# A change to a kernel

A Trainium2 kernel in raw Bass. Each change is traced through the code before it is run; then its result is given, and at the end why.

## The inputs

The reference program's inputs, by name, type and shape:

~~~text
L0_attn_x: float32 [1, 4096, 256]
L0_attn_Wq: float32 [256, 256]
L0_attn_bq: float32 [256]
L0_attn_Wk: float32 [2, 256, 256]
L0_attn_bk: float32 [2, 256]
L0_attn_Wv: float32 [2, 256, 256]
L0_attn_bv: float32 [2, 256]
L0_attn_Wo: float32 [256, 256]
L0_attn_bo: float32 [256]
L0_attn_ln_g: float32 [256]
L0_attn_ln_b: float32 [256]
L0_ffn_gate_w: float32 [256, 8]
L0_ffn_bias: float32 [8]
L0_ffn_up_w: float32 [8, 256, 1024]
L0_ffn_up_b: float32 [8, 1024]
L0_ffn_down_w: float32 [8, 1024, 256]
L0_ffn_down_b: float32 [8, 256]
L0_ffn_sw_up: float32 [256, 1024]
L0_ffn_sb_up: float32 [1024]
L0_ffn_sw_down: float32 [1024, 256]
L0_ffn_sb_down: float32 [256]
L0_c: float32 [1, 256]
L0_wmod: float32 [256, 1536]
~~~

## The kernel

This version passes the check below. Parts that the changes do not touch are left out, as marked.

~~~python
# ... lines 1 to 3 stand in the diff
ALU = mybir.AluOpType
ACT = mybir.ActivationFunctionType
F32 = mybir.dt.float32
F32R = mybir.dt.float32r
BF16 = mybir.dt.bfloat16
U32 = mybir.dt.uint32
I32 = mybir.dt.int32
AX = mybir.AxisListType
P = 128
N, C = 4096, 256
NT = N // P
TG = 4
NG = NT // TG
CK = C // P
HEADS, D = 16, 16
KV = 2
E, TOPK = 8, 2
INNER = 4 * C
MK = INNER // P
TR = 2 * P
REG = N + TR
# ... lines 25 to 31 left out
EPS_LN, EPS = 1e-5, 1e-6
HALF = 512
SRAW = 229312 - 2 * CK * INNER * 4
class Map:
    def __init__(self, nc, start):
        self.nc, self.at = nc, start
# ... lines 38 to 45 left out
def adaln_block(nc, x, Wq, bq, Wk, bk, Wv, bv, Wo, bo, ln_g, ln_b, gate_w, gate_b, up_w, up_b,
# ... lines 47 to 49 left out
    sem = lambda name: ctx.enter_context(nc.semaphore(name))
# ... lines 51 to 57 left out
    def wait(eng, semaphore, value):
        eng.wait_ge(semaphore, value)
        if not isinstance(value, int):
            eng.sem_inc(waited, 1)
# ... lines 62 to 77 stand in the diff
    one_f = keep("one_f", [P, P], F32)
    x_at = keep.at
    X = keep("X", [P, NT, C], F32)
    mv1 = keep("mv1", [P, NT, 2], F32)
    rs1 = keep("rs1", [P, 4, NT], F32)
    gate_a = keep("gate_a", [P, C], F32)
    scale_b = keep("scale_b", [P, C], F32)
    shift_b = keep("shift_b", [P, C], F32)
    gate_fb = keep("gate_fb", [P, C], F32)
    bo_row = keep("bo_row", [P, C], F32)
    sbd_row = keep("sbd_row", [P, C], F32)
    idt = keep("idt", [P, NT], U32)
# ... lines 90 to 96 stand in the diff
    etab = keep("etab", [P, ETL], I32)
    ktab = keep("ktab", [P, ETL], I32)
    stab = keep("stab", [P, ETL], I32)
    rtab = keep("rtab", [P, ETL], I32)
    ntab = keep("ntab", [P, ETL], I32)
    vtab = keep("vtab", [P, ETL - FULL], I32)
    ubias = keep("ubias", [P, E * MK], F32)
    phase = keep.at
    att = Map(nc, phase)
    su = att("su", [P, 2, CK, INNER], F32R)
# ... lines 107 to 114 stand in the diff
    bq_col = att("bq_col", [P, CK], F32)
    tri = att("tri", [P, P], BF16)
    one_b = att("one_b", [P, P], BF16)
    q_at = att.at
# ... lines 119 to 150 left out
    gw_raw = b1("gw_raw", [P, CK, E], F32)
# ... lines 152 to 159 left out
    sq_a = Map(nc, SRAW)("sq_a", [P, TG, CK, HALF], F32)
    b2 = Map(nc, after_q)
    q5 = b2("q5", [P, CK, HALF], F32)
    sq_c = b2("sq_c", [P, CK, HALF], F32)
    nq = b2("nq", [P, 2, NG * TG * HEADS], F32)
    square_of = lambda g: (sq_a[:, 3], sq_a[:, 2], ksq[:], sq_c[:], sq_a[:, 0], sq_a[:, 1], sq_a[:, 2], sq_a[:, 3])[g]
    DONE = 3
    NQ = TG * HEADS
# ... lines 168 to 176 left out
    c_col = b1("c_col", [P, CK], F32)
    c_act = b1("c_act", [P, CK], F32)
    s_col = b1("s_col", [P, CK], F32)
# ... lines 180 to 186 stand in the diff
    x_in = [sem(f"x_in{g}") for g in range(5)]
    x_of = (0, 1, 2, 3, 3, 4, 4, 4)
    (consts, c_silu, c_spread, mod_mm, mod_ok, wt_mm, wa_ok, w_hi1, w_lo1, kb_mm, kb_ok, qb_mm, qb_ok, pool0,
# ... lines 190 to 201 left out
    later = lambda g, n: not isinstance(g, int) or g >= n
# ... lines 203 to 207 left out
    with ExitStack() as mem, nc.Block(no_gpsimd_drain=True) as block:
# ... lines 209 to 212 left out
        def _(sp):
# ... lines 214 to 217 left out
            sp.dma_start(X[:, 0:TG], x_v[:, 0:TG]).then_inc(x_in[0], 16)
            sp.dma_start(bk_row[:], bk.rearrange("k c -> (k c)").partition_broadcast(P)).then_inc(ld_b, 16)
            sp.dma_start(bq_col[:], bq.rearrange("(k p) -> p k", p=P)).then_inc(ld_b, 16)
            for g in (1, 2):
                sp.dma_start(X[:, TG * g:TG * g + TG], x_v[:, TG * g:TG * g + TG]).then_inc(x_in[x_of[g]], 16)
# ... lines 223 to 225 left out
            for g in (3, 4):
                sp.dma_start(X[:, TG * g:TG * g + TG], x_v[:, TG * g:TG * g + TG]).then_inc(x_in[x_of[g]], 16)
# ... lines 228 to 234 stand in the diff
                (gw_raw[:], gate_w.rearrange("(k p) e -> p k e", p=P)),
                (ub_raw[:], up_b.rearrange("e (m p) -> (e m) p", p=P)),
            ):
                sp.dma_start(dst, src).then_inc(ld_row, 16)
            for g in range(5, NG):
                sp.dma_start(X[:, TG * g:TG * g + TG], x_v[:, TG * g:TG * g + TG]).then_inc(x_in[x_of[g]], 16)
# ... lines 241 to 246 left out
        def _(pool):
            step = [0]
            def link(ins):
                step[0] += 1
                ins.then_inc(pool0, 1)
                pool.wait_ge(pool0, step[0])
# ... lines 253 to 263 left out
            for k in range(CK):
                ins = nc.gpsimd.affine_select(out=eye2[:, k], in_=eye2[:, k], compare_op=ALU.not_equal, fill=1.0,
                                              base=P * k, pattern=[[-1, C]], channel_multiplier=1)
            link(ins)
            nc.gpsimd.memset(expo[:, 0], 0.5)
            nc.gpsimd.memset(expo[:, 1], -0.5).then_inc(consts, 1)
# ... lines 270 to 276 stand in the diff
                                         base=0, pattern=[[-D, P // D]], channel_multiplier=1))
            link(nc.gpsimd.affine_select(out=heads[:], in_=heads[:], compare_op=ALU.is_ge, fill=0.0,
                                         base=D - 1, pattern=[[D, P // D]], channel_multiplier=-1))
            bl = blocks[:].rearrange("p (h d) -> p h d", d=D)
            link(nc.gpsimd.affine_select(out=bl, in_=one_f[:].rearrange("p (h d) -> p h d", d=D),
                                         compare_op=ALU.is_ge, fill=0.0,
                                         base=0, pattern=[[-D, P // D], [0, D]], channel_multiplier=1))
            link(nc.gpsimd.affine_select(out=bl, in_=bl, compare_op=ALU.is_ge, fill=0.0,
                                         base=D - 1, pattern=[[D, P // D], [0, D]], channel_multiplier=-1))
            link(nc.gpsimd.iota(idt[:], [[1, NT]], base=0, channel_multiplier=NT))
            link(nc.gpsimd.iota(idb[:, :, 0:1], [[1, NT], [0, 1]], base=BIG, channel_multiplier=NT,
                                allow_small_or_imprecise_dtypes=True))
            link(nc.gpsimd.iota(idb[:, :, 1:2], [[2, NT], [0, 1]], base=1, channel_multiplier=2 * NT,
                                allow_small_or_imprecise_dtypes=True))
            link(nc.gpsimd.iota(iota_e[:], [[1, E]], base=0, channel_multiplier=0,
                                allow_small_or_imprecise_dtypes=True))
            link(nc.gpsimd.iota(reg_e[:], [[REG, E]], base=0, channel_multiplier=0,
# ... lines 294 to 301 stand in the diff
                nc.gpsimd.tensor_tensor(wA[:, 3 + i], wA[:, 3 + i], eye2[:], ALU.add).then_inc(v_eye, 1)
            rstd(2)
# ... lines 304 to 327 left out
            def split(n):
# ... lines 329 to 335 left out
                nc.gpsimd.tensor_tensor(w[:, 1], src, f32(w[:, 0]), ALU.subtract).then_inc(sw_lo, 1)
# ... lines 337 to 345 left out
        def _(act):
# ... lines 347 to 451 left out
            nc.scalar.activation(q5[:], qT[:, :, 0:HALF], ACT.Identity, bias=expo[:, 0, 0:1]).then_inc(q_pre, 1)
# ... lines 453 to 464 left out
        def _(pe):
# ... lines 466 to 557 left out
            def output():
                pe.wait_ge(row_cp, 1)
                weight(5, 0).then_inc(wo_mm, 1)
                pe.wait_ge(ld_row, 16 * N_ROW)
                pe.wait_ge(v_raw, 2)
                nc.tensor.transpose(psG[:, 2, 0:E * MK], ub_raw[:], ident[0:E * MK, 0:E * MK]).then_inc(ub_mm, 1)
# ... lines 564 to 645 left out
        def _(dve):
            def statistics(g):
                dve.wait_ge(x_in[x_of[g]], 16 * x_of.count(x_of[g]))
                for n in range(TG * g, TG * g + TG):
                    nc.vector.bn_stats(bn0[:, n], X[:, n]).then_inc(x_stat, 1)
# ... lines 651 to 667 left out
            nc.vector.tensor_copy(c_rows[:], c_act[:].unsqueeze(2).broadcast_to([P, CK, P])).then_inc(c_spread, 1)
# ... lines 669 to 674 left out
            nc.vector.tensor_copy(sa_rows[:], psG[:, 0, 0:CK].unsqueeze(2).broadcast_to([P, CK, P])).then_inc(mod_ok, 1)
# ... lines 676 to 699 left out
            def body(g, more):
# ... lines 701 to 705 left out
                def reduce(t):
                    dve.wait_ge(k_sq, TG * g + t + 1)
                    nc.vector.tensor_reduce(kss[:, t], ksq[:, t % 2].rearrange("p (h d) -> p h d", d=D),
                                            AX.X, ALU.add).then_inc(k_red, 1)
                n = [0]
                def link(ins):
                    n[0] += 1
                    ins.then_inc(k_inv, 1)
                    dve.wait_ge(k_inv, INVERSE * g + n[0])
# ... lines 715 to 718 left out
                if not g:
# ... lines 720 to 724 left out
                    dve.wait_ge(ld_row, 16 * N_ROW)
# ... lines 726 to 773 left out
            def chain(ins):
# ... lines 775 to 778 left out
            nc.vector.tensor_copy(nq[:, 0, 0:NQ], psT[:, 1, 0:NQ]).then_inc(nm_ev, 1)
# ... lines 780 to 803 left out
            nc.vector.tensor_copy(nq[:, 0, NQ:DONE * NQ], psT[:, 1, NQ:DONE * NQ]).then_inc(nm_ev, 1)
    oz = b2("oz", [P, TG, C], F32)
    bn2 = b2("bn2", [P, 2, TG, 6], F32)
    mv2 = b2("mv2", [P, 2, TG, 2], F32)
# ... lines 808 to 814 stand in the diff
    ghi = b2("ghi", [P, 3, HALF], F32R)
    glo = b2("glo", [P, 3, HALF], F32R)
# ... lines 817 to 837 stand in the diff
    ntl = b2("ntl", [P, E], F32)
    used = b2("used", [P, E], F32)
# ... lines 840 to 848 left out
    tcmp = gej[:].rearrange("p j e -> p (j e)")[:, 0:E * NT // 2].rearrange("p (e t) -> p e t", e=E)
    tabf = b2("tabf", [P, 4, ETL], F32)
    pari = b2("pari", [P, ETL], I32)
    cap = b2("cap", [P, E], F32)
# ... lines 853 to 876 left out
    def load_rows(sp, row, u):
        sp.dma_start(hin[:, u], hs[bass.ds(row, TR), 0:C].rearrange("(h p) c -> p h c", p=P)).then_inc(h_in[u], 16)
    def load_tails(sp, row, u):
        sp.dma_start(meta[:, u], hs[bass.ds(row, TR), C:ROW].rearrange("(h p) c -> p h c", p=P)).then_inc(m_in[u], 16)
    up_v = up_w.rearrange("e (k p) n -> e p k n", p=P)
    down_v = down_w.rearrange("e (k p) n -> e p k n", p=P)
    def weights(sp, e):
        sp.dma_start(raw_up[:], up_v[bass.ds(e, 1)].rearrange("a p k n -> p (a k) n")).then_inc(up_in, 16)
        sp.dma_start(raw_dn[:], down_v[bass.ds(e, 1)].rearrange("a p k n -> p (a k) n")).then_inc(dn_in, 16)
    def split_hi(act, n, s, which=(0, 1), halves=(0, 1)):
# ... lines 887 to 893 left out
    def split_lo(dve, n, s, which=(0, 1), halves=(0, 1)):
        for i in which:
            src = (raw_up, raw_dn)[i][:].rearrange("p k n -> p (k n)")
            hi, lo = [(wup, wdn)[i][s][:, a].rearrange("p k n -> p (k n)") for a in range(2)]
            for h in halves:
                at = slice(h * W // 2, (h + 1) * W // 2)
                dve.wait_ge(w_hi, 4 * n + 2 * i + h + 1)
                ins = nc.vector.tensor_tensor(lo[:, at], src[:, at], f32(hi[:, at]), ALU.subtract)
            if halves[-1] == 1:
# ... lines 903 to 912 stand in the diff
        body(1, 1, True, True)
        body(2, 0, True, True)
# ... lines 915 to 919 left out
    PASSES = ((0, 0), (0, 1), (1, 0))
    psY = ctx.enter_context(nc.psum_tensor("psY", [P, 2, HALF], F32))
    with ExitStack() as mem, nc.Block(no_gpsimd_drain=True) as block:
        psU = mem.enter_context(nc.psum_tensor("psU", [P, 2, HALF], F32))
# ... lines 924 to 930 stand in the diff
        def _(pe):
            def body(g, q, att_on, ffn_on):
                f, r = g - 1, 1 - q
                first = isinstance(g, int) and g == 0
# ... lines 935 to 950 left out
                def outs(h):
                    if not h:
                        pe.wait_ge(q_pre, g + 1)
                    if later(g, 1):
                        pe.wait_ge(th_lo, 2 * g) if h else pe.wait_ge(x_ev, 2 * g - 1)
# ... lines 956 to 961 left out
                def turn_z(k):
                    pe.wait_ge(zo_ok, TG * g + TG)
                    if later(g, 1):
                        pe.wait_ge(th_lo, 2 * g - 1 + k)
# ... lines 966 to 968 left out
                def attend(h):
                    if not h:
                        pe.wait_ge(o_ev, 2 * g + 1)
                        pe.wait_ge(tz_lo, 2 * g + 2)
# ... lines 973 to 980 left out
                    mm.then_inc(a_mm, 1)
                def turn_h(k):
                    pe.wait_ge(h2_ok, TG * g + TG)
                    pe.wait_ge(x_ev, 2 * g + 2)
                    for t in range(TG):
                        mm = nc.tensor.transpose(psZ[:, k, t * P:(t + 1) * P], h2[:, q, t, k * P:(k + 1) * P], ident[:])
                    mm.then_inc(th_mm, 1)
                def gate():
                    pe.wait_ge(th_lo, 2 * f + 2)
                    if later(f, 1):
                        pe.wait_ge(u_g, MK * f)
                    else:
# ... lines 993 to 1001 stand in the diff
                    wait(pe, gt_cp, f + 1)
# ... lines 1003 to 1010 stand in the diff
                    nc.tensor.matmul(psM[:, RANK:RANK + TG * E], tri[:], ohb[:].rearrange("p t e -> p (t e)"),
                                     start=True, stop=False, skip_group_check=True)
# ... lines 1013 to 1020 left out
                    mm.then_inc(rt_mm, 1)
                def up(m):
                    if later(f, 1) or m >= 2:
                        pe.wait_ge(u_g, MK * f + m - 1)
                    if m == 0:
                        pe.wait_ge(th_lo, 2 * f + 2)
# ... lines 1027 to 1065 left out
                if isinstance(g, int) and g == 1:
                    pe.wait_ge(gt_ev, 1)
# ... lines 1068 to 1103 left out
        def _(act):
            def body(g, q, att_on, ffn_on):
# ... lines 1106 to 1109 left out
                def gelu(m):
# ... lines 1111 to 1113 left out
                    nc.scalar.activation(gf[:, m % 2], psU[:, m % 2], ACT.Gelu, bias=sbu[:, m:m + 1]).then_inc(u_g, 1)
# ... lines 1115 to 1118 left out
                def query(n, o):
                    act.wait_ge(q_mm, CK * n + o + 1)
                    nc.scalar.activation(qT[:, o, HALF * n:HALF * n + HALF], (psU, psY)[n - LATER][:, o], ACT.Silu,
                                         bias=bq_col[:, o:o + 1]).then_inc(q_silu, 1)
                def square(n):
                    act.wait_ge(q_silu, CK * n + CK)
# ... lines 1125 to 1135 stand in the diff
                            split_hi(act, 0, 0, (0,), (m - 5,))
# ... lines 1137 to 1143 stand in the diff
                if first:
                    query(LATER, 0)
                if att_on:
# ... lines 1147 to 1172 left out
        def _(dve):
            def body(g, q, att_on, ffn_on):
                f, r = g - 1, 1 - q
                def tile(t):
                    return X[:, bass.ds(TG * g + t, 1), :].rearrange("p a c -> p (a c)")
                def norm_read(lo, hi):
# ... lines 1179 to 1187 stand in the diff
                    inv = nq[:, 1, bass.ds(NQ * g + 2 * h * HEADS, 2 * HEADS)].unsqueeze(2).broadcast_to([P, 2 * HEADS, D])
                    nc.vector.tensor_tensor(oz[:, 2 * h:2 * h + 2].rearrange("p t (h d) -> p (t h) d", d=D),
                                            out_bank[h].rearrange("p (h d) -> p h d", d=D), inv, ALU.mult
                                            ).then_inc(o_ev, 1)
                def out_stats(h):
                    wait(dve, o_ev, 2 * g + h + 1)
                    for t in (2 * h, 2 * h + 1):
                        nc.vector.bn_stats(bn2[:, 0, t], oz[:, t]).then_inc(self2, 1)
# ... lines 1196 to 1198 left out
                def out_norm():
                    dve.wait_ge(rstd2, 2 * g + 1)
                    for t in range(TG):
                        nc.vector.tensor_scalar(oz[:, t], oz[:, t], mv2[:, 0, t, 0:1], rs2[:, 0, 1, t:t + 1],
                                                ALU.subtract, ALU.mult).then_inc(zo_ok, 1)
                def low_z(k):
                    dve.wait_ge(tz_hi, 2 * g + k + 1)
                    nc.vector.tensor_tensor(zT[:, 1, k], psZ[:, k], f32(zT[:, 0, k]), ALU.subtract).then_inc(tz_lo, 1)
                def x_read(h):
                    dve.wait_ge(a_mm, 2 * g + h + 1)
                    dve.wait_ge(xb_ok, 16 * g + 16)
                    pair = X[:, bass.ds(TG * g + 2 * h, 2), :].rearrange("p t c -> p (t c)")
                    nc.vector.tensor_tensor(pair, sum_bank[h], pair, ALU.add).then_inc(x_ev, 1)
                    wait(dve, x_ev, 2 * g + h + 1)
                    for t in (2 * h, 2 * h + 1):
                        nc.vector.bn_stats(bn2[:, 1, t], tile(t)).then_inc(self2, 1)
# ... lines 1215 to 1224 stand in the diff
                def x_norm():
                    dve.wait_ge(rstd2, 2 * g + 2)
                    if later(g, 2):
                        dve.wait_ge(th_mm, 2 * g - 2)
                        dve.wait_ge(scat, 16 * TG * TOPK * (g - 1))
                    for t in range(TG):
                        wait(dve, z2_ok, TG * g + t + 1)
                        nc.vector.scalar_tensor_tensor(h2[:, q, t, 0:C], z2[:, t], rs2[:, 1, 1, t:t + 1], shift_b[:],
                                                       ALU.mult, ALU.add).then_inc(h2_ok, 1)
                def low_h(k):
                    dve.wait_ge(th_hi, 2 * g + k + 1)
                    nc.vector.tensor_tensor(h2T[:, q, 1, k], psZ[:, k], f32(h2T[:, q, 0, k]), ALU.subtract
                                            ).then_inc(th_lo, 1)
                def low_g(m):
                    if ffn_on:
                        dve.wait_ge(u_hi, MK * f + m + 1)
                        nc.vector.tensor_tensor(glo[:, m % 3], gf[:, m % 2], f32(ghi[:, m % 3]), ALU.subtract
                                                ).then_inc(u_lo, 1)
                ROUTE = 20
                n = [0]
# ... lines 1245 to 1304 stand in the diff
                    dve.wait_ge(d_mm, MK * f + MK)
                    if later(f, 1):
                        dve.wait_ge(sh_st, 16 * f)
                    for h in range(2):
                        nc.vector.scalar_tensor_tensor(sh[:, 2 * h:2 * h + 2],
                                                       psY[:, h].rearrange("p (t c) -> p t c", c=C), 0.1,
                                                       sbd_row[:].unsqueeze(1).broadcast_to([P, 2, C]),
                                                       ALU.mult, ALU.add).then_inc(sh_ev, 1)
                if not att_on:
# ... lines 1314 to 1320 stand in the diff
                    place()
                    low_g(1)
                    low_g(2)
                    dve.wait_ge(rt_dve, ROUTE * NG)
# ... lines 1325 to 1332 left out
                    low_g(6)
                    table_slots()
                    low_g(7)
# ... lines 1336 to 1380 stand in the diff
                ins.then_inc(rq_ok, 1)
                dve.wait_ge(rq_ok, nn[0])
            tn = [0]
            def link(ins):
                tn[0] += 1
                ins.then_inc(tb_d, 1)
                dve.wait_ge(tb_d, tn[0])
# ... lines 1388 to 1394 stand in the diff
                link(nc.vector.tensor_tensor(gecm[:], io_t[:].unsqueeze(2).broadcast_to([P, ETL, E]), per_tile(tend[:]),
                                             ALU.is_ge))
                last = gecm[:, :, 0:E - 1]
# ... lines 1398 to 1404 stand in the diff
                link(nc.vector.tensor_reduce(nxt[:], tsel[:], AX.X, ALU.add))
                link(nc.vector.scalar_tensor_tensor(nxt[:], nxt[:], float(E), nxt[:], ALU.is_lt, ALU.mult))
                link(nc.vector.tensor_tensor(nxt[:], nxt[:], used[:], ALU.mult))
# ... lines 1408 to 1415 left out
            def table_spans():
                last = gecm[:, :, 0:E - 1]
                link(nc.vector.tensor_scalar(jump[:], ntl[:], -float(TR), float(REG), ALU.mult, ALU.add))
# ... lines 1419 to 1425 stand in the diff
                last = gecm[:, :, 0:E - 1]
                link(nc.vector.tensor_tensor(gej[:, :, 0:E - 1], last, per_tile(dcap[:, 0:E - 1]), ALU.mult))
                link(nc.vector.tensor_reduce(tabf[:, 1], gej[:, :, 0:E - 1], AX.X, ALU.add))
                link(nc.vector.scalar_tensor_tensor(tabf[:, 1], tabf[:, 1], cap[:, 0:1], nomf[:], ALU.add, ALU.min))
# ... lines 1430 to 1442 left out
            pf_ok = sem("pf_ok")
            staggered(dve, body)
        @block.gpsimd
        def _(pool):
            def body(g, q, att_on, ffn_on):
                f, r = g - 1, 1 - q
                def rstd(i):
# ... lines 1450 to 1452 left out
                    nc.gpsimd.tensor_tensor(rs2[:, i, 1], rs2[:, i, 0], expo[:, 1, 0:TG], ALU.pow).then_inc(rstd2, 1)
                def bias(g):
                    xg = X[:, bass.ds(TG * g, TG), :]
                    pool.dma_start(xg, bo_row[:].unsqueeze(1).broadcast_to([P, TG, C]), accum_op=ALU.add
                                   ).then_inc(xb_ok, 16)
                def scatter():
                    if isinstance(f, int) and f == 0:
                        pool.wait_ge(pad_st, 16 * E)
                    wait(pool, pos_ok, f + 1)
# ... lines 1462 to 1478 stand in the diff
                n[0] += 1
                ins.then_inc(tb_pool, 1)
                wait(pool, tb_pool, n[0])
            link(nc.gpsimd.iota(io_t[:], [[1, ETL]], base=0, channel_multiplier=0,
                                allow_small_or_imprecise_dtypes=True))
            link(nc.gpsimd.iota(io_k[:], [[0, E], [TR, NT // 2]], base=0, channel_multiplier=0,
                                allow_small_or_imprecise_dtypes=True))
# ... lines 1486 to 1495 left out
        def _(sp):
            sp.wait_ge(tb_c, 1)
            for e in range(E):
                sp.dma_start(hs[e * REG:e * REG + TR, :].rearrange("(h p) c -> p h c", p=P),
                             prow[:].unsqueeze(1).broadcast_to([P, 2, ROW])).then_inc(pad_st, 16)
# ... lines 1501 to 1503 left out
            for f in range(NG - 1):
                sp.wait_ge(sh_ev, 2 * f + 2)
                sp.dma_start(shd_v[:, bass.ds(TG * f, TG), :], sh[:]).then_inc(sh_st, 16)
                sp.wait_ge(x_ev, 2 * f + 2)
                sp.dma_start(xr_v[:, bass.ds(TG * f, TG), :], X[:, bass.ds(TG * f, TG), :]).then_inc(x_st, 16)
            sp.wait_ge(x_ev, 2 * NG)
            sp.dma_start(xr_v[:, TG * (NG - 1):NT, :], X[:, TG * (NG - 1):NT, :]).then_inc(x_st, 16)
# ... lines 1511 to 1514 left out
            sp.wait_ge(scat, 16 * TG * TOPK * NG)
# ... lines 1516 to 1540 left out
    MC = MK // 2
    def tiles(eng, body, last=None):
# ... lines 1543 to 1563 left out
    with ExitStack() as mem, nc.Block(no_gpsimd_drain=True) as block:
        psU = mem.enter_context(nc.psum_tensor("psUp", [P, MC, HALF], F32))
# ... lines 1566 to 1568 left out
        def _(sp):
# ... lines 1570 to 1597 left out
            sp.dma_start(shd_v[:, TG * (NG - 1):NT, :], sh[:]).then_inc(sh_st, 16)
            sp.dma_start(dbias[:], down_b.partition_broadcast(P)).then_inc(db_in, 16)
# ... lines 1600 to 1665 left out
        def _(act):
# ... lines 1667 to 1678 left out
            def chunk(j, u, e, c):
# ... lines 1680 to 1682 left out
                for m in range(2):
                    nc.scalar.activation(gu[:, c % 2, m], psU[:, c, m * TR:(m + 1) * TR], ACT.Gelu,
                                         bias=ubias[:, bass.ds(e * MK + 2 * c + m, 1)]).then_inc(eu_g, 1)
# ... lines 1686 to 1701 left out
            def last(j):
# ... lines 1703 to 1723 left out
        def _(dve):
# ... lines 1725 to 1731 left out
            def low(j, u):
                dve.wait_ge(ht_hi, j + 1)
                nc.vector.tensor_tensor(eT[:, u, 1].rearrange("p k n -> p (k n)"), psH[:],
                                        f32(eT[:, u, 0].rearrange("p k n -> p (k n)")), ALU.subtract).then_inc(ht_lo, 1)
            def low_g(j, u, c):
                dve.wait_ge(eu_hi, MC * j + c + 1)
                nc.vector.tensor_tensor(gTl[:, u, 2 * c:2 * c + 2], gu[:, c % 2],
                                        f32(gTh[:, u, 2 * c:2 * c + 2]), ALU.subtract).then_inc(eu_lo, 1)
            def targets(j, u, i):
# ... lines 1741 to 1744 left out
                tok, half, hi = [meta[:, u, :, n:n + 1].rearrange("p h a -> p (h a)") for n in (E + 1, E + 2, E + 3)]
                nc.vector.scalar_tensor_tensor(own[:], hi, nomf[:, bass.ds(j, 1)], hi, ALU.is_ge, ALU.mult).then_inc(ix_c, 1)
# ... lines 1747 to 1750 left out
                nc.vector.scalar_tensor_tensor(widx[:, u], sec[:], float(BIG), half, ALU.mult, ALU.add).then_inc(ix_ok, 1)
                nc.vector.scalar_tensor_tensor(oidx[:, u], sec[:], -float(BIG), tok, ALU.mult, ALU.add).then_inc(ix_ok, 1)
            def result(j, u, e):
# ... lines 1754 to 1756 left out
                nc.vector.tensor_tensor(yc[:], psE[:, u].rearrange("p (h c) -> p h c", c=C),
                                        dbias[:, bass.ds(e, 1), :].broadcast_to([P, 2, C]), ALU.add).then_inc(ey_ev, 1)
# ... lines 1759 to 1797 left out
            def last(j):
# ... lines 1799 to 1836 left out
        def _(pool):
# ... lines 1838 to 1851 left out
            def body(j, u, more, i):
# ... lines 1853 to 1855 left out
                for h in range(2):
                    first = bass.IndirectOffsetOnAxis(ap=widx[:, u, h:h + 1], axis=0)
# ... lines 1858 to 1869 left out
            def last(j):
# ... lines 1871 to 1873 left out
            nc.gpsimd.iota(iota_h[:], [[P, 2]], base=0, channel_multiplier=1,
                           allow_small_or_imprecise_dtypes=True).then_inc(io_ok, 1)
# ... lines 1876 to 1899 left out
~~~

## The check

Each version is built for the chip and then run in the instruction-level simulator with its race detector on. The run must end, and the outputs must be finite and agree with the reference within bounds. A version can fail by a data race, a semaphore race, a deadlock, NaN or inf, wrong values, a read of memory that it has not written, or a refusal by the build. The simulator fills memory that was never written with NaN and refuses most reads of bytes that still belong to an earlier tile. The race detector takes semaphore waits and drains, with what follows from them, as order. Queue order serves between TensorE's matmuls and transposes, except in the row-tile case below; on another engine it does not order a compute instruction's write after an earlier compute instruction's read, whatever the distance. It also counts as data races, when nothing orders them, two engines on one PSUM bank and 32-partition quadrant, reads included; two matmuls from different row tiles of one tiling mode into one bank and quadrant; and two Pool instructions in which different Q7 cores both read or both write the same 16 partitions, the cores being counted from each operand's start partition. A wait on an engine's compute instruction covers its earlier compute instructions. Most reads of SBUF or PSUM bytes last written under another tensor's name are refused, padding included.

## Change 1, to the kernel above

~~~diff
--- before.py
+++ after.py
@@ -1,3 +1,4 @@
+import math
 from contextlib import ExitStack
 import concourse.bass as bass
 from concourse import mybir
@@ -62,16 +63,18 @@
     def inverse_guess(link, y, x, t):
         link(nc.vector.tensor_scalar(t.bitcast(I32), x.bitcast(I32), 1, None, ALU.logical_shift_right))
         link(nc.vector.tensor_scalar(y.bitcast(I32), t.bitcast(I32), -1.0, float(0x5F3759DF), ALU.mult, ALU.add))
-    def inverse_step(link, y, x, t, n):
+    def inverse_slope(link, y, x, t):
         link(nc.vector.tensor_tensor(t, y, y, ALU.mult))
         link(nc.vector.scalar_tensor_tensor(t, x, -0.5, t, ALU.mult, ALU.mult))
+    def inverse_move(link, y, t, n):
         if n == 2:
             link(nc.vector.scalar_tensor_tensor(t, y, -EPS, t, ALU.mult, ALU.add))
         link(nc.vector.scalar_tensor_tensor(y, t, 1.5, y, ALU.add, ALU.mult))
     def inverse_norm(link, y, x, t):
         inverse_guess(link, y, x, t)
         for n in range(3):
-            inverse_step(link, y, x, t, n)
+            inverse_slope(link, y, x, t)
+            inverse_move(link, y, t, n)
     INVERSE = 12
     keep = Map(nc, -(-nc.sbuf_base // 64) * 64)
     ident = keep("ident", [P, P], F32)
@@ -90,7 +93,8 @@
     idb = keep("idb", [P, NT, 2], F32)
     rowf = keep("rowf", [P, ETL], F32)
     nomf = keep("nomf", [P, ETL], F32)
-    run = keep("run", [P, E], F32)
+    runs = keep("runs", [P, 2, E], F32)
+    run = runs[:, 0]
     expo = keep("expo", [P, 2, 128], F32)
     iota_e = keep("iota_e", [P, E], F32)
     reg_e = keep("reg_e", [P, E], F32)
@@ -107,8 +111,8 @@
     sd = att("sd", [P, 2, MK, C], F32R)
     wo_at = att.at
     wo = att("wo", [P, 2, CK, C], F32R)
-    gw = att("gw", [P, 2, CK, E], F32R)
-    gb_row = att("gb_row", [P, E], F32)
+    gw = att("gw", [P, CK, 2, E], F32R)
+    gb_col = att("gb_col", [P, 1], F32)
     sbu = att("sbu", [P, MK], F32)
     state = att("state", [P, CK, P], F32)
     heads = att("heads", [P, P // D], F32)
@@ -180,7 +184,7 @@
     sa_col = b1("sa_col", [P, CK], F32)
     sa_rows = b1("sa_rows", [P, CK, P], F32)
     assert b1.at <= SRAW, (b1.at, SRAW)
-    N_ROW = 9
+    N_ROW = 10
     ld_c, ld_ma, ld_mb, ld_b, ld_row, ld_sh, ld_v = [sem(n) for n in (
         "ld_c", "ld_ma", "ld_mb", "ld_b", "ld_row", "ld_sh", "ld_v")]
     ld_w = [sem(f"ld_w{i}") for i in range(3)]
@@ -228,7 +232,8 @@
             for dst, src in (
                 (bv_row[:], bv.rearrange("k c -> (k c)").partition_broadcast(P)),
                 (bo_row[:], bo.partition_broadcast(P)), (sbd_row[:], sb_down.partition_broadcast(P)),
-                (gb_row[:], gate_b.partition_broadcast(P)),
+                (gb_col[0:E], gate_b.rearrange("(e a) -> e a", a=1)),
+                (gb_col[E:2 * E], gate_b.rearrange("(e a) -> e a", a=1)),
                 (lng_col[:], ln_g.rearrange("(k p) -> p k", p=P)),
                 (lnb_col[:], ln_b.rearrange("(k p) -> p k", p=P)),
                 (sbu[:], sb_up.rearrange("(k p) -> p k", p=P)),
@@ -270,7 +275,8 @@
             rstd(0)
             nc.gpsimd.memset(one_b[:], 1.0)
             link(nc.gpsimd.memset(one_f[:], 1.0))
-            nc.gpsimd.memset(run[:], 0.0)
+            nc.gpsimd.memset(run, 0.0)
+            nc.gpsimd.iota(runs[:, 1], [[REG, E]], base=0, channel_multiplier=0, allow_small_or_imprecise_dtypes=True)
             link(nc.gpsimd.affine_select(out=tri[:], in_=one_b[:], compare_op=ALU.is_gt, fill=0.0, base=0,
                                          pattern=[[1, P]], channel_multiplier=-1))
             link(nc.gpsimd.affine_select(out=heads[:], in_=one_f[:, :P // D], compare_op=ALU.is_ge, fill=0.0,
@@ -294,8 +300,9 @@
                                 allow_small_or_imprecise_dtypes=True))
             rstd(1)
             pool.wait_ge(ld_row, 16 * N_ROW)
-            link(nc.gpsimd.tensor_copy(gw[:, 0], gw_raw[:]))
-            nc.gpsimd.tensor_tensor(gw[:, 1], gw_raw[:], f32(gw[:, 0]), ALU.subtract)
+            link(nc.gpsimd.tensor_copy(gw[:, :, 0], gw_raw[:]))
+            nc.gpsimd.tensor_tensor(gw[:, :, 1], gw_raw[:], f32(gw[:, :, 0]), ALU.subtract)
+            nc.gpsimd.tensor_scalar(gb_col[0:2 * E], gb_col[0:2 * E], 0.5, None, ALU.mult)
             nc.gpsimd.tensor_scalar(sbd_row[:], sbd_row[:], 0.1, None, ALU.mult)
             for i in range(KV):
                 pool.wait_ge(v_raw, i + 1)
@@ -808,7 +815,7 @@
     rs2 = b2("rs2", [P, 2, 2, TG], F32)
     zT = b2("zT", [P, 2, CK, HALF], F32R)
     z2 = b2("z2", [P, TG, C], F32)
-    lgT = z2[0:E, 0:HALF // C].rearrange("e a c -> e (a c)")
+    lgT = z2[0:2 * E, 0:HALF // C].rearrange("e a c -> e (a c)")
     assert b2.at <= late_at, (b2.at, late_at)
     b2 = Map(nc, late_at)
     gf = b2("gf", [P, 2, HALF], F32)
@@ -817,21 +824,24 @@
     assert b2.at >= late_end, (b2.at, late_end)
     h2 = b2("h2", [P, 2, TG, ROW], F32)
     lg = b2("lg", [P, TG, E], F32)
-    sc = b2("sc", [P, TG, E], F32)
+    ex = b2("ex", [P, TOPK, TG], F32)
+    sc = b2("sc", [P, TOPK, TG], F32)
+    inv_e = b2("inv_e", [P, TOPK, TG], F32)
     h2T = b2("h2T", [P, 2, 2, CK, HALF], F32R)
     sh = b2("sh", [P, TG, C], F32)
     mx = b2("mx", [P, TG, E], F32)
     ix = b2("ix", [P, TG, E], U32)
-    ixf = b2("ixf", [P, TG, TOPK], F32)
+    ixf = b2("ixf", [P, TOPK, TG], F32)
     oh = b2("oh", [P, TOPK, TG, E], F32)
     ohb = b2("ohb", [P, TG, E], BF16)
     rk = b2("rk", [P, TG, E], F32)
-    rk2 = b2("rk2", [P, TG, E], F32)
-    pf = b2("pf", [P, TG, TOPK], F32)
-    post = b2("post", [P, 2, TG, TOPK], U32)
+    rk2 = b2("rk2", [P, TOPK, TG, E], F32)
+    pf = b2("pf", [P, TOPK, TG], F32)
+    post = b2("post", [P, 2, TOPK, TG], U32)
+    sg = b2("sg", [P, TOPK, TG], F32)
     dn = b2("dn", [P, 2, TG], F32)
-    wt = b2("wt", [P, TG, TOPK], F32)
-    wd = b2("wd", [P, 2, TG, E], F32)
+    wt = b2("wt", [P, TOPK, TG], F32)
+    wd = b2("wd", [P, TOPK, TG, E], F32)
     io_t = b2("io_t", [P, ETL], F32)
     io_v = b2("io_v", [P, ETL - FULL], F32)
     io_k = b2("io_k", [P, E, NT // 2], F32)
@@ -903,10 +913,10 @@
                 ins.then_inc(w_ok, 1)
     names = ("o_mm", "o_ev", "stat2", "self2", "rse2",
              "rstd2", "zo_ok", "tz_mm", "tz_hi", "tz_lo", "xb_ok", "a_mm", "x_ev", "z2_ok", "h2_set", "h2_ok",
-             "th_mm", "th_hi", "th_lo", "gt_row", "gt_cp", "gt_mm", "gt_ev", "gt_sc", "rt_dve", "rt_oh", "rt_mm", "pos_ok",
+             "th_mm", "th_hi", "th_lo", "gt_row", "gt_cp", "gt_mm", "gt_ev", "mx_ok", "ex_ok", "sg_ok", "rt_dve", "rt_oh", "rt_mm", "pos_ok",
              "scat", "u_mm", "u_g", "u_hi", "u_lo", "d_mm", "sh_ev", "sh_st", "x_st", "zero_st")
     (o_mm, o_ev, stat2, self2, rse2, rstd2, zo_ok, tz_mm, tz_hi,
-     tz_lo, xb_ok, a_mm, x_ev, z2_ok, h2_set, h2_ok, th_mm, th_hi, th_lo, gt_row, gt_cp, gt_mm, gt_ev, gt_sc, rt_dve, rt_oh,
+     tz_lo, xb_ok, a_mm, x_ev, z2_ok, h2_set, h2_ok, th_mm, th_hi, th_lo, gt_row, gt_cp, gt_mm, gt_ev, mx_ok, ex_ok, sg_ok, rt_dve, rt_oh,
      rt_mm, pos_ok, scat, u_mm, u_g, u_hi, u_lo, d_mm, sh_ev, sh_st, x_st, zero_st) = [sem(n) for n in names]
     def staggered(eng, body):
         body(0, 0, True, False)
@@ -924,7 +934,7 @@
         psZ = mem.enter_context(nc.psum_tensor("psZ", [P, 2, HALF], F32))
         psO = mem.enter_context(nc.psum_tensor("psO", [P, HALF], F32))
         psM = mem.enter_context(nc.psum_tensor("psM", [P, HALF], F32))
-        GATE, RANK, TOTAL = 64, 96, 128
+        GATE, RANK, TOTAL = 64, 128, 160
         out_bank = (psO[:], psZ[:, 0])
         sum_bank = (psO[:], psZ[:, 1])
         @block.tensor
@@ -993,9 +1003,9 @@
                         pe.wait_ge(q_silu, CK * NG)
                     n = 0
                     for k in range(CK):
-                        for a, b in PASSES:
-                            mm = nc.tensor.matmul(psU[0:E, 1], gw[:, b, k], h2T[:, r, a, k],
-                                                  start=(n == 0), stop=(n == 5))
+                        for a in range(2):
+                            mm = nc.tensor.matmul(psU[0:2 * E, 1], gw[:, k].rearrange("p b e -> p (b e)"), h2T[:, r, a, k],
+                                                  start=(n == 0), stop=(n == 2 * CK - 1))
                             n += 1
                     mm.then_inc(gt_row, 1)
                 def turn_gate():
@@ -1003,8 +1013,8 @@
                     if isinstance(f, int) and f == 0:
                         pe.wait_ge(nm_ev, 2)
                     for t in range(TG):
-                        mm = nc.tensor.transpose(psM[:, GATE + t * E:GATE + (t + 1) * E],
-                                                 lgT[:, t * P:(t + 1) * P], ident[0:E, 0:E])
+                        mm = nc.tensor.transpose(psM[:, GATE + t * 2 * E:GATE + (t + 1) * 2 * E],
+                                                 lgT[:, t * P:(t + 1) * P], ident[0:2 * E, 0:2 * E])
                     mm.then_inc(gt_mm, 1)
                 def rank():
                     pe.wait_ge(rt_oh, f + 1)
@@ -1125,11 +1135,7 @@
                     nc.scalar.activation(square_of(n), qT[:, :, HALF * n:HALF * n + HALF], ACT.Square,
                                          bias=expo[:, 0, 0:1]).then_inc(sq_ok, 1)
                 first = isinstance(g, int) and g == 0
-                def score():
-                    act.wait_ge(gt_ev, f + 1)
-                    nc.scalar.activation(sc[:], lg[:], ACT.Sigmoid).then_inc(gt_sc, 1)
                 if not att_on:
-                    score()
                     for m in range(MK):
                         gelu(m)
                         if m in (5, 6):
@@ -1137,7 +1143,6 @@
                     return
                 if ffn_on:
                     gelu(0)
-                    score()
                     gelu(1)
                     gelu(2)
                     gelu(3)
@@ -1179,9 +1184,15 @@
                     dve.wait_ge(nm_mm, hi)
                     nc.vector.tensor_copy(nq[:, 0, lo * NQ:hi * NQ], psM[:, lo * NQ:hi * NQ]).then_inc(nm_ev, 1)
                     dve.wait_ge(nm_ev, 3)
-                def norms_inverse(lo, hi):
+                def norms_guess(lo, hi):
                     at = slice(lo * NQ, hi * NQ)
-                    inverse_norm(chain, nq[:, 1, at], nq[:, 0, at], oz[:].rearrange("p t c -> p (t c)")[:, at])
+                    inverse_guess(chain, nq[:, 1, at], nq[:, 0, at], spare[lo][:, 0:(hi - lo) * NQ])
+                def norms_slope(lo, hi):
+                    at = slice(lo * NQ, hi * NQ)
+                    inverse_slope(chain, nq[:, 1, at], nq[:, 0, at], spare[lo][:, 0:(hi - lo) * NQ])
+                def norms_move(n, lo, hi):
+                    at = slice(lo * NQ, hi * NQ)
+                    inverse_move(chain, nq[:, 1, at], spare[lo][:, 0:(hi - lo) * NQ], n)
                 first = isinstance(g, int) and g == 0
                 def out_read(h):
                     dve.wait_ge(o_mm, 2 * g + h + 1)
@@ -1215,10 +1226,10 @@
                     for t in (2 * h, 2 * h + 1):
                         wait(dve, self2, 8 * g + TG + t + 1)
                         nc.vector.bn_aggr(mv2[:, 1, t], bn2[:, 1, t]).then_inc(stat2, 1)
-                def x_mean():
-                    if later(g, 1):
+                def x_mean(h):
+                    if later(g, 1) and not h:
                         dve.wait_ge(h2_ok, TG * g)
-                    for t in range(TG):
+                    for t in (2 * h, 2 * h + 1):
                         wait(dve, stat2, 8 * g + TG + t + 1)
                         nc.vector.scalar_tensor_tensor(z2[:, t], tile(t), mv2[:, 1, t, 0:1], scale_b[:],
                                                        ALU.subtract, ALU.mult).then_inc(z2_ok, 1)
@@ -1245,60 +1256,66 @@
                 def step(ins):
                     n[0] += 1
                     ins.then_inc(rt_dve, 1)
+                def settled():
                     wait(dve, rt_dve, ROUTE * f + n[0])
                 def gate_copy():
                     dve.wait_ge(gt_row, f + 1)
                     dve.wait_ge(h2_ok, TG * f + TG)
-                    nc.vector.tensor_copy(lgT, psU[0:E, 1]).then_inc(gt_cp, 1)
+                    nc.vector.tensor_scalar(lgT, psU[0:2 * E, 1], gb_col[0:2 * E, 0:1], None, ALU.add).then_inc(gt_cp, 1)
                 def gate_read():
                     dve.wait_ge(gt_mm, f + 1)
-                    nc.vector.tensor_tensor(lg[:], psM[:, GATE:GATE + TG * E].rearrange("p (t e) -> p t e", e=E),
-                                            gb_row[:].unsqueeze(1).broadcast_to([P, TG, E]), ALU.add
-                                            ).then_inc(gt_ev, 1)
-                def best():
-                    wait(dve, gt_sc, f + 1)
+                    parts = psM[:, GATE:GATE + TG * 2 * E].rearrange("p (t b e) -> p t b e", b=2, e=E)
+                    nc.vector.tensor_reduce(lg[:], parts.rearrange("p t b e -> p t e b"), AX.X, ALU.add).then_inc(gt_ev, 1)
+                def tops():
+                    wait(dve, gt_ev, f + 1)
                     for t in range(TG):
-                        step(nc.vector.max(mx[:, t], sc[:, t]))
+                        step(nc.vector.max(mx[:, t], lg[:, t]))
+                    settled()
+                    nc.vector.sem_inc(mx_ok, 1)
+                def places():
                     for t in range(TG):
-                        step(nc.vector.max_index(ix[:, t], mx[:, t], sc[:, t]))
-                def choose():
-                    choose_two()
-                    choose_rest()
+                        step(nc.vector.max_index(ix[:, t], mx[:, t], lg[:, t]))
                 def choose_two():
-                    step(nc.vector.tensor_copy(ixf[:], ix[:, :, 0:TOPK]))
-                    for k in range(TOPK):
-                        step(nc.vector.tensor_tensor(oh[:, k], iota_e[:].unsqueeze(1).broadcast_to([P, TG, E]),
-                                                     ixf[:, :, k:k + 1].broadcast_to([P, TG, E]), ALU.is_equal))
+                    settled()
+                    step(nc.vector.tensor_copy(ixf[:], ix[:, :, 0:TOPK].rearrange("p t k -> p k t")))
+                    settled()
+                    step(nc.vector.tensor_tensor(oh[:], iota_e[:].unsqueeze(1).unsqueeze(1).broadcast_to([P, TOPK, TG, E]),
+                                                 ixf[:].unsqueeze(3).broadcast_to([P, TOPK, TG, E]), ALU.is_equal))
+                    settled()
                     nc.vector.tensor_tensor(ohb[:], oh[:, 0], oh[:, 1], ALU.add).then_inc(rt_oh, 1)
                 def choose_rest():
-                    step(nc.vector.tensor_tensor(dn[:, 0], mx[:, :, 0], mx[:, :, 1], ALU.add))
-                    step(nc.vector.tensor_scalar(dn[:, 0], dn[:, 0], EPS, None, ALU.add))
+                    wait(dve, sg_ok, f + 1)
+                    step(nc.vector.reciprocal(sg[:], sc[:]))
+                    settled()
+                    step(nc.vector.scalar_tensor_tensor(dn[:, 0], sg[:, 0], EPS, sg[:, 1], ALU.add, ALU.add))
+                    settled()
                     step(nc.vector.reciprocal(dn[:, 1], dn[:, 0]))
-                    step(nc.vector.scalar_tensor_tensor(wt[:], mx[:, :, 0:TOPK], 0.1,
-                                                        dn[:, 1].unsqueeze(2).broadcast_to([P, TG, TOPK]),
+                    settled()
+                    step(nc.vector.scalar_tensor_tensor(wt[:], sg[:], 0.1, dn[:, 1].unsqueeze(1).broadcast_to([P, TOPK, TG]),
                                                         ALU.mult, ALU.mult))
                     if isinstance(f, int) and f == 0:
                         dve.wait_ge(h2_set, 1)
-                    for k in range(TOPK):
-                        last = nc.vector.tensor_tensor(wd[:, k], oh[:, k], wt[:, :, k:k + 1].broadcast_to([P, TG, E]),
-                                                       ALU.mult)
-                    step(last)
-                    nc.vector.tensor_tensor(h2[:, r, :, C + 1:C + 1 + E], wd[:, 0], wd[:, 1], ALU.add)
                     nc.vector.tensor_copy(h2[:, r, :, C:C + 1].bitcast(U32), idt[:, bass.ds(TG * f, TG)].unsqueeze(2))
                     nc.vector.tensor_copy(h2[:, r, :, C + E + 1:C + E + 3], idb[:, bass.ds(TG * f, TG)])
+                    settled()
+                    step(nc.vector.tensor_tensor(wd[:], oh[:], wt[:].unsqueeze(3).broadcast_to([P, TOPK, TG, E]), ALU.mult))
+                    settled()
+                    nc.vector.tensor_tensor(h2[:, r, :, C + 1:C + 1 + E], wd[:, 0], wd[:, 1], ALU.add)
                 def place():
                     dve.wait_ge(rt_mm, f + 1)
                     step(nc.vector.tensor_tensor(rk[:], psM[:, RANK:RANK + TG * E].rearrange("p (t e) -> p t e", e=E),
-                                                 run[:].unsqueeze(1).broadcast_to([P, TG, E]), ALU.add))
-                    step(nc.vector.tensor_tensor(rk[:], rk[:], reg_e[:].unsqueeze(1).broadcast_to([P, TG, E]), ALU.add))
-                    step(nc.vector.tensor_tensor(run[:], psM[:, TOTAL:TOTAL + E], run[:], ALU.add))
-                    for k in range(TOPK):
-                        nc.vector.tensor_tensor(rk2[:], rk[:], oh[:, k], ALU.mult).then_inc(pf_ok, 1)
-                        dve.wait_ge(pf_ok, 2 * TOPK * f + 2 * k + 1)
-                        nc.vector.tensor_reduce(pf[:, :, k], rk2[:], AX.X, ALU.add).then_inc(pf_ok, 1)
-                        dve.wait_ge(pf_ok, 2 * TOPK * f + 2 * k + 2)
-                    nc.vector.tensor_tensor(h2[:, r, :, C + E + 3:C + E + 4], pf[:, :, 0:1], pf[:, :, 1:2], ALU.max)
+                                                 runs[:, 1:2].broadcast_to([P, TG, E]), ALU.add))
+                    settled()
+                    step(nc.vector.tensor_tensor(rk2[:], oh[:], rk[:].unsqueeze(1).broadcast_to([P, TOPK, TG, E]), ALU.mult))
+                    step(nc.vector.tensor_tensor(runs[:], runs[:], psM[:, TOTAL:TOTAL + E].unsqueeze(1).broadcast_to([P, 2, E]),
+                                                 ALU.add))
+                    settled()
+                    step(nc.vector.tensor_reduce(pf[:], rk2[:], AX.X, ALU.add))
+                    settled()
+                    nc.vector.tensor_tensor(h2[:, r, :, C + E + 3:C + E + 4], pf[:, 0].unsqueeze(2), pf[:, 1].unsqueeze(2),
+                                            ALU.max)
                     step(nc.vector.tensor_copy(post[:, r], pf[:]))
+                    settled()
                     assert n[0] == ROUTE
                     nc.vector.sem_inc(pos_ok, 1)
                 def shared_read(f):
@@ -1314,7 +1331,8 @@
                     gate_copy()
                     shared_read(f - 1)
                     gate_read()
-                    best()
+                    tops()
+                    places()
                     choose_two()
                     low_g(0)
                     choose_rest()
@@ -1336,45 +1354,70 @@
                     table_next()
                     split_lo(dve, 0, 0, (0,), (1,))
                     return
+                second = isinstance(g, int) and g == 1
+                third = isinstance(g, int) and g == 2
+                if first:
+                    norms_guess(1, 3)
                 out_read(0)
                 if ffn_on:
                     gate_copy()
                 out_stats(0)
+                if first:
+                    norms_slope(1, 3)
+                    norms_move(0, 1, 3)
                 if ffn_on:
                     gate_read()
                     if later(f, 1):
                         shared_read(f - 1)
+                low_g(0)
                 out_read(1)
-                low_g(0)
                 out_stats(1)
+                if first:
+                    norms_slope(1, 3)
+                    norms_move(1, 1, 3)
+                low_g(1)
                 if ffn_on:
-                    best()
-                low_g(1)
-                if isinstance(g, int) and g == 1:
+                    tops()
+                if second:
                     norm_read(3, NG)
+                if third:
+                    norms_slope(3, NG)
                 out_norm()
                 low_g(2)
+                if first:
+                    norms_slope(1, 3)
+                    norms_move(2, 1, 3)
+                if ffn_on:
+                    places()
+                if second:
+                    norms_guess(3, NG)
+                    norms_slope(3, NG)
+                    norms_move(0, 3, NG)
+                    norms_slope(3, NG)
+                if third:
+                    norms_move(2, 3, NG)
                 low_z(0)
                 low_z(1)
-                if first:
-                    norms_inverse(1, 3)
                 low_g(3)
                 if ffn_on:
-                    choose()
+                    choose_two()
+                    choose_rest()
                 x_read(0)
                 low_g(4)
+                x_mean(0)
+                if second:
+                    norms_move(1, 3, NG)
                 x_read(1)
-                x_mean()
+                x_mean(1)
                 low_g(5)
-                low_g(6)
-                x_norm()
-                low_g(7)
                 if ffn_on:
                     place()
+                x_norm()
+                low_g(6)
+                low_g(7)
                 low_h(0)
                 low_h(1)
-                if isinstance(g, int) and g in (1, 2):
-                    norms_inverse(*((3, 5), (5, NG))[g - 1])
+            spare = {1: sh[:].rearrange("p t c -> p (t c)"), 3: sq_a[:, 0].rearrange("p k n -> p (k n)")}
             nn = [INVERSE]
             def chain(ins):
                 nn[0] += 1
@@ -1388,7 +1431,7 @@
             per_tile = lambda a: a.unsqueeze(1).broadcast_to([P, ETL, a.shape[-1]])
             def table_experts():
                 dve.wait_ge(tb_c, 1)
-                link(nc.vector.tensor_tensor(tcmp, run[:].unsqueeze(2).broadcast_to([P, E, NT // 2]), io_k[:], ALU.is_gt))
+                link(nc.vector.tensor_tensor(tcmp, run.unsqueeze(2).broadcast_to([P, E, NT // 2]), io_k[:], ALU.is_gt))
                 link(nc.vector.tensor_reduce(ntl[:], tcmp, AX.X, ALU.add))
                 link(nc.vector.tensor_tensor(tsel[:], upto[:], ntl[:].unsqueeze(1).broadcast_to([P, E, E]), ALU.mult))
                 link(nc.vector.tensor_reduce(tend[:], tsel[:], AX.X, ALU.add))
@@ -1398,7 +1441,7 @@
                 link(nc.vector.tensor_reduce(tabf[:, 0], last, AX.X, ALU.add))
                 nc.vector.tensor_copy(etab[:], tabf[:, 0]).then_inc(tab_ok, 1)
             def table_used():
-                link(nc.vector.tensor_scalar(used[:], run[:], 0.0, None, ALU.is_gt))
+                link(nc.vector.tensor_scalar(used[:], run, 0.0, None, ALU.is_gt))
                 link(nc.vector.tensor_tensor(tbeg[:], tend[:], ntl[:], ALU.subtract))
                 link(nc.vector.tensor_tensor(tsel[:], tend[:].unsqueeze(2).broadcast_to([P, E, E]),
                                              tend[:].unsqueeze(1).broadcast_to([P, E, E]), ALU.is_ge))
@@ -1419,7 +1462,7 @@
                 link(nc.vector.tensor_tensor(gej[:, :, 0:E - 1], last, per_tile(jump[:, 0:E - 1]), ALU.mult))
                 link(nc.vector.tensor_reduce(tabf[:, 2], gej[:, :, 0:E - 1], AX.X, ALU.add))
                 link(nc.vector.scalar_tensor_tensor(nomf[:], io_t[:], float(TR), tabf[:, 2], ALU.mult, ALU.add))
-                link(nc.vector.tensor_scalar(cap[:], run[:], -float(TR), 0.0, ALU.add, ALU.max))
+                link(nc.vector.tensor_scalar(cap[:], run, -float(TR), 0.0, ALU.add, ALU.max))
                 link(nc.vector.tensor_tensor(cap[:], cap[:], reg_e[:], ALU.add))
                 link(nc.vector.tensor_tensor(dcap[:, 0:E - 1], cap[:, 1:E], cap[:, 0:E - 1], ALU.subtract))
             def table_rows():
@@ -1462,17 +1505,27 @@
                     for t in range(TG):
                         for k in range(TOPK):
                             nc.gpsimd.indirect_dma_start(
-                                out=hs[:, :], out_offset=bass.IndirectOffsetOnAxis(ap=post[:, r, t, k:k + 1], axis=0),
+                                out=hs[:, :], out_offset=bass.IndirectOffsetOnAxis(ap=post[:, r, k, t:t + 1], axis=0),
                                 in_=h2[:, r, t], in_offset=None).then_inc(scat, 16)
+                def growth():
+                    wait(pool, mx_ok, f + 1)
+                    nc.gpsimd.tensor_tensor(ex[:], inv_e[:], mx[:, :, 0:TOPK].rearrange("p t k -> p k t"), ALU.pow
+                                            ).then_inc(ex_ok, 1)
+                    wait(pool, ex_ok, f + 1)
+                    nc.gpsimd.tensor_scalar(sc[:], ex[:], 1.0, None, ALU.add).then_inc(sg_ok, 1)
                 if att_on:
                     if isinstance(g, int) and g == 0:
                         bias(0)
                     rstd(0)
+                if ffn_on:
+                    growth()
+                if att_on:
                     rstd(1)
                 if att_on and not (isinstance(g, int) and g == NG - 1):
                     bias(g + 1)
                 if ffn_on:
                     scatter()
+            nc.gpsimd.memset(inv_e[:], float(math.exp(-1.0)))
             nc.gpsimd.memset(h2[:, :, :, C:ROW], 0.0).then_inc(h2_set, 1)
             n = [0]
             def link(ins):
~~~

### Trace

1. Hunks in diff order.
   - `math` is imported. `inverse_step` splits into `inverse_slope` and `inverse_move`.
   - `run` becomes `runs[:, 0]`, with `runs[:, 1]` beside it.
   - `gw` becomes [P, CK, 2, E]. `gb_row` becomes `gb_col` [P, 1]. `N_ROW` goes from 9 to 10, with two bias DMAs.
   - Pool adds an iota for `runs[:, 1]` and halves `gb_col`.
   - `lgT` takes 16 partitions. `ex`, `inv_e` and `sg` are new, and `sc`, `ixf`, `rk2`, `pf`, `post` and `wt` are reshaped.
   - `gt_sc` gives way to `mx_ok`, `ex_ok` and `sg_ok`. RANK and TOTAL move to 128 and 160.
   - The gate matmul has 4 passes of 16 rows. ACT's `score` goes and Pool's `growth` comes.
   - Route waits move into `settled`. Norm inversion is spread over bodies 0, 1 and 2 with `spare` scratch.
   - `x_mean` is halved, and `place` runs before `x_norm`. Scatter indexes `post[:, r, k, t:t + 1]`.

2. Row loads. The list has bv, bo, sbd, two gb, lng, lnb, sbu, gw_raw and ub_raw, ten in all. Every wait is `16 * N_ROW` = 160. Partitions 0 to 15 of `gb_col` are filled by two 8-row DMAs, and Pool waits 160 before it halves exactly those rows. The halving stands beside the scaling of `sbd_row`, ahead of the `v_eye` increments. A wait on a Pool compute instruction covers its earlier compute instructions.

3. Gate arithmetic. The stationary `gw[:, k]` is [128, 16]: columns 0–7 high, 8–15 low. With `n` from 0 to 3, start is at 0 and stop at 3. Rows 0–7 hold hi·(hi+lo), rows 8–15 hold lo·(hi+lo), and each gets b/2. Four transposes of [16, 128] fill psM columns 64 to 127. `gate_read` views them as t, e, b with steps 16, 1, 8 and sums b, so the full logit plus b results. Three free dims and one PSUM input are used.

4. psM columns. GATE is 64..127, RANK 128..159, TOTAL 160..167, and norms 3 to 7 start at 3·64 = 192. Nothing overlaps. Does the bank clash with `norm_read(3, NG)` in body 1? `gate_read` has waited `gt_mm`, and `rank` waits `rt_oh`, which follows `norm_read` in Vector order. Both sides are held off.

5. `ROUTE = 20`. `tops` has 4 steps and `places` 4, making 8. `choose_two` has ixf and oh, making 10. `choose_rest` has sg, dn0, dn1, wt and wd, making 15. `place` has rk, rk2, runs, pf and post, making 20. The assertion holds, and the waits reach 20f + 20. For f = 0 the values run 4, 8, 9, 10, 11 and on to 20; for f = 7 they end at 160.

6. Does removing the wait after each step leave a same-engine read unordered? ixf to oh, oh to ohb, sg to dn0, dn0 to dn1, dn1 to wt, wt to wd, wd to h2, rk to rk2, rk2 to pf and pf to post each have a `settled()` between. The Vector page says its drain does not protect such a read, so these waits matter, and they are present. `runs[:]` is rewritten after the `settled()` that covers rk's read. The h2 max writes without a step, but the wait on the later `post` step covers it before `pos_ok`.

7. Pool `growth`. `inv_e` is memset before the Pool `link` chain, whose `tb_pool` waits cover it. `tops` waits `gt_ev`, runs four maxima, settles, then increments `mx_ok`. Pool computes (1/e)^logit, waits `ex_ok`, adds 1 and increments `sg_ok`. The reciprocal gives the sigmoid, and sigmoid keeps logit order, so the chosen experts agree. On reuse, body f+1 rewrites `mx` after Vector waited `sg_ok` f+1. Pool rewrites `ex` and `sc` only after the next `mx_ok`, which follows both that wait and the settled reciprocal.

8. Can `growth` ahead of `rstd(1)` block? `tops` stands before `out_norm` and waits for `gt_ev`, which `gate_read` raises after `gt_mm`. `rstd(0)` is issued earlier on Pool, so `out_norm` proceeds. `bias(g + 1)` is not needed until the next body. No cycle appears.

9. ACT loses its wait on `gt_ev`. The reader of `lg` is now Vector, which waits `gt_ev` itself. The printed gelu writes `gf`; its own waits are in lines left out, and none of its printed operands is `lg` or `sc`.

10. Norm scratch. Range (1, 3): body 0 does guess, then three slope/move pairs, n = 0, 1, 2. It uses 128 columns of `sh`; the first `shared_read` is in body 2. Range (3, 8) takes 320 columns of `sq_a[:, 0]`. Body 1 does guess, slope, move 0, slope and later move 1; body 2 does slope and move 2. The first use is body 3. `square_of(4)` is also `sq_a[:, 0]`, but `norm_read` waits `nm_mm` 8 before the guess writes it. The scratch must survive from slope to move 1 across `low_z` and `x_read`; no printed instruction writes it there. The raw weights may share this region; the SP lines that issue their first load are left out.

11. `place` now precedes `x_norm`. `post[:, r]` and the h2 tail of slot r were last read by scatter f−2 = g−3. In body g−1, `x_norm` waited `scat` ≥ 128(g−2), which covers scatters 0 to g−3. For g = 3 that is 128, scatter 0. For g = 8 it is 768, scatters 0 to 5. Both slots are free.

12. Could that move make a cycle with TensorE? `place` needs `rt_mm`, and `rank` needs `rt_oh`, already given. A cycle needs `turn_h`, or a down matmul needing `low_g(6)`, to stand before `rank` in the TensorE body; that call order is left out. Nothing printed shows such a cycle.

13. `x_mean(0)` runs before `x_read(1)`. It waits stat2 8g + 5 and 8g + 6, both from `x_read(0)`. z2 also holds `lgT`, and `gate_read` has waited for the transposes. The later half waits 8g + 7 and 8g + 8 after `x_read(1)`.

14. Slots and values. `runs[:, 1]` starts at e·REG, at most 30464, exact in fp32, and grows with `run`, so rank + run + region is unchanged. `post[:, r]` is [P, 2, 4], and the scatter takes k then t to match. Space changes by a few hundred bytes; the total cannot be formed.

15. The forecast is a pass. The riskiest new access is the `sq_a[:, 0]` scratch in body 1, closed on the PE side by `dve.wait_ge(nm_mm, hi)` with hi = 8. The remaining doubt is the unprinted TensorE order around `rank` (a hang) and the unprinted first weight load (a race).

Verdict before the run: it passes the check (chance of passing: 69 in 100).

### Result

The version failed with a semaphore race.

~~~text
SemaphoreRace: Pool (I-5579) increments semaphore 222:scat from 128 to 144 and is not ordered after DVE (I-4546)'s wait for it >= 128, which can be met by Pool (I-5541) (incremented it to 16), Pool (I-5544) (incremented it to 32), Pool (I-5547) (incremented it to 48), Pool (I-5550) (incremented it to 64), Pool (I-5553) (incremented it to 80), Pool (I-5556) (incremented it to 96), Pool (I-5559) (incremented it to 112), Pool (I-5562) (incremented it to 128) and also by Pool (I-5544) (incremented it to 32), Pool (I-5547) (incremented it to 48), Pool (I-5550) (incremented it to 64), Pool (I-5553) (incremented it to 80), Pool (I-5556) (incremented it to 96), Pool (I-5559) (incremented it to 112), Pool (I-5562) (incremented it to 128) and this update: on hardware the wait may pass after either.
~~~

## Trying a fix

The message sets Pool's I-5579, raising `scat` from 128 to 144, against DVE's wait I-4546 for at least 128. Each scatter has TG·TOPK = 8 DMAs of 16, so I-5541 to I-5562 are scatter 0, and I-5579 opens scatter 1 in body 2. The wait is `x_norm`'s, 128(g - 1) at g = 2. Scatter 1 waits only for `pos_ok` 2, which `place` gives. The change put `place()` before `x_norm()`, so that signal now leaves before the wait, and scatter 1's completion can replace one of scatter 0's in the count. Every later attention body has the same order. A repair must put the wait ahead of `pos_ok`. Moving it alone to just before `place()` keeps the new call order and still precedes the h2 writes.

~~~diff
--- before.py
+++ after.py
@@ -1238,5 +1238,4 @@
                     if later(g, 2):
                         dve.wait_ge(th_mm, 2 * g - 2)
-                        dve.wait_ge(scat, 16 * TG * TOPK * (g - 1))
                     for t in range(TG):
                         wait(dve, z2_ok, TG * g + t + 1)
@@ -1411,4 +1410,6 @@
                 x_mean(1)
                 low_g(5)
+                if later(g, 2):
+                    dve.wait_ge(scat, 16 * TG * TOPK * (g - 1))
                 if ffn_on:
                     place()
~~~

In each body from 2 on, Vector now waits for scatter g - 2 before `pos_ok` releases scatter g - 1, so every uncounted `scat` increment follows the wait. Scatter g - 2 was released in body g - 1, so the earlier wait should close no cycle. `x_norm` still writes h2 after it, and no space or step count changes. The doubts left are a second fault behind this one: the `sq_a` scratch against the unprinted first weight load, or the unprinted TensorE order. Chance of passing: 77 in 100.

The patched version passed the check.

The pass confirms that the earlier wait closes the race, but not what a chip would have lost; the patched version was not run on one. The patch cures the fault: `place()`, and with it the issue of scatter g - 1, now waits for scatter g - 2 to complete. "A repair must put the wait ahead of `pos_ok`" is too strong: Pool could wait for the earlier scatter before issuing the next. "In each body from 2 on" is too wide: the `if not att_on` branch has no such wait and, without `x_norm()`, needs none.

## Why change 1 failed

An uncounted increment that could otherwise replace a counted one in the count is safe only when ordered after the wait or after the counted increments. The old call order, `x_norm()` before `place()`, gave the first. On a chip, the Trainium skill's DMA page states that when DMAs in flight share a semaphore, a later one's early engine completions can fill the count. `x_norm` could then overwrite `h2[:, 0]` while scatter 0 still reads it. No run shows that corruption.

The trace in hindsight. Step 11 found the right move but asked only whether the slots were free: "In body g−1, `x_norm` waited `scat` ≥ 128(g−2), which covers scatters 0 to g−3." The arithmetic is right. It assumed that reaching a count identifies which DMAs had finished, and did not ask whether later increments could already be issued while the wait was pending. It also left out `x_norm`'s own write of slot q, the slot that scatter g − 2 reads.

Step 7 names the wrong body: `mx` is rewritten for route f + 1 in body f + 2, since in body f + 1 the maxima come before the wait for `sg_ok` f + 1. The order that it concludes holds.

Step 15 named the `sq_a[:, 0]` scratch as the riskiest access and repeated step 12's doubt about the TensorE order around `rank`. The patched version keeps both the scratch and `place()` before `x_norm()`, and it passed, so neither the feared race nor the feared hang showed in the check.

To carry over. For a wait for at least a count, check that each increment it does not count is ordered after the wait or after the counted increments, above all when a step that releases such increments is moved ahead of the wait. A correct threshold does not show this.
